# A change to a kernel

A Trainium2 kernel in raw Bass. Each change is traced through the code before it is run; then its result is given, and at the end why.

## The inputs

The reference program's inputs, by name, type and shape:

~~~text
x: float32 [64, 32, 256]
ctx_768: float32 [64, 257, 192]
mask_BxS2_bf1: bool [64, 257]
L0_xattn_Wq: float32 [256, 256]
L0_xattn_Wk: float32 [192, 256]
L0_xattn_Wv: float32 [192, 256]
L0_xattn_Wo: float32 [256, 256]
L0_attn_Wq: float32 [256, 256]
L0_attn_bq: float32 [256]
L0_attn_Wk: float32 [256, 256]
L0_attn_bk: float32 [256]
L0_attn_Wv: float32 [256, 256]
L0_attn_bv: float32 [256]
L0_ffn_Wr: float32 [256, 8]
L0_ffn_br: float32 [8]
L0_ffn_W1: float32 [8, 256, 1024]
L0_ffn_b1: float32 [8, 1024]
L0_ffn_W2: float32 [8, 1024, 512]
L0_ffn_b2: float32 [8, 512]
L0_ffn_W3: float32 [8, 512, 256]
L0_ffn_b3: float32 [8, 256]
~~~

## The kernel

This version passes the check below. Parts that the changes do not touch are left out, as marked.

~~~python
import math
from contextlib import ExitStack
import concourse.bass as bass
from concourse import mybir
F32 = mybir.dt.float32
F32R = mybir.dt.float32r
BF16 = mybir.dt.bfloat16
I32 = mybir.dt.int32
U8 = mybir.dt.uint8
ACT = mybir.ActivationFunctionType
ALU = mybir.AluOpType
AX = mybir.AxisListType
P = 128
EPS = 1e-5
MASKED = -1.0e30
def perceiver_kernel(nc, x, ctx_turned, last_turned, mask, Wq, Wk, Wv, Wo, lWq_turned, lbq, lWk_turned, lbk, lWv, lbv,
                     Wr, br, W1, b1, W2, b2, W3, b3, out):
    B, S, D = x.shape
    JM, C = ctx_turned.shape[2], Wk.shape[0]
    J = JM + 1
    HEADS, HD = 16, D // 16
    GROUPS = HEADS * S // P
# ... lines 23 to 25 left out
    BT = P // S
    TILES = B * S // P
    C2 = C - P
    E = Wr.shape[1]
# ... lines 30 to 37 left out
    HI, LO = 0, 1
    x_rows = x.rearrange("b s d -> (b s) d")
    out_rows = out.rearrange("b s d -> (b s) d")
    with ExitStack() as stack:
# ... lines 42 to 45 left out
        def over(name, place, at, shape, dt=F32):
            return nc.alloc_sbuf_tensor_at(name, shape, dt, offset=address[place] + 4 * at, align_bytes=4)
        def sem(name):
            return stack.enter_context(nc.semaphore(name))
# ... lines 50 to 55 left out
        ps_m = bank("ps_m")
# ... lines 57 to 66 left out
        ident = sb("ident", [P, P])
# ... lines 68 to 72 left out
        lw_qk = over("lw_qk", "area", place23(0, HI), [P, 2, D])
        lw_v = over("lw_v", "area", place23(0, HI) + 2 * D, [P, 2, D + 1])
        lw_turned = over("lw_turned", "area", place23(0, LO), [P, 2, 2, D])
        wq = over("wq", "area", place23(0, HI) + 6 * D, [P, 2, D])
        wo = over("wo", "area", place1(1, HI), [P, 2, D])
        wr = sb("wr", [P, 2, E])
        lbias = sb("lbias", [P, 4])
        lq_bias = sb("lq_bias", [P, 2])
# ... lines 81 to 96 left out
        xt = sb("xt", [P, D])
        xn1 = sb("xn1", [P, D])
        turned0 = over("turned0", "area", place1(1, HI) + 2 * D + BT * J, [P, 3 * P])
# ... lines 100 to 113 left out
        xn2 = sb("xn2", [P, D])
        turned4 = over("turned4", "area", place1(2, HI) + 8 * JM + 2 * GROUPS * P, [P, 4 * P])
        lqk = sb("lqk", [P, 4, P])
        lv = sb("lv", [P, D + 1])
        lprob = sb("lprob", [P, P])
# ... lines 119 to 121 left out
        x3n = sb("x3n", [P, 2 * D])
# ... lines 123 to 131 left out
        before = sb("before", [P, P], BF16)
# ... lines 133 to 139 left out
        first = sb("first", [P, TILES])
# ... lines 141 to 193 left out
        rounded = sem("rounded")
# ... lines 195 to 226 left out
        wq_in = sem("wq_in")
# ... lines 228 to 234 left out
        wv_split = sem("wv_split")
        last_step = sem("last_step")
        last_copied = sem("last_copied")
        last_in = sem("last_in")
        x_in = sem("x_in")
        xr_in = sem("xr_in")
        ctx_in = [sem(f"ctx_in{i}") for i in range(BT)]
# ... lines 242 to 247 left out
        mask_in = [sem(f"mask_in{i}") for i in range(BT)]
        k_filled = sem("k_filled")
# ... lines 250 to 256 stand in the diff
        exp_done = sem("exp_done")
        p_filled = sem("p_filled")
# ... lines 259 to 266 left out
        m_filled = sem("m_filled")
        m_emptied = sem("m_emptied")
        fused_filled = sem("fused_filled")
        fused_copied = sem("fused_copied")
        band_done = sem("band_done")
        xn1_done = sem("xn1_done")
        xn2_done = sem("xn2_done")
        x2_kept_done = sem("x2_kept_done")
        xn3_done = sem("xn3_done")
        rows_done = sem("rows_done")
        linv_done = sem("linv_done")
        lexp_done = sem("lexp_done")
# ... lines 279 to 282 left out
        waits_ended = sem("waits_ended")
        out_stored = sem("out_stored")
# ... lines 285 to 295 stand in the diff
            return T + 1 < TILES, 1 <= T <= TILES, 2 <= T <= TILES + 1
# ... lines 297 to 308 stand in the diff
            for q in range(AHEAD):
                step(q, 0, q)
            with eng.Fori(1, SLOTS // AHEAD) as run:
# ... lines 312 to 338 left out
        def _(sp):
# ... lines 340 to 344 left out
            def load_x(dst, T, s):
                sp.dma_start(dst[:, :], x_rows.rearrange("(t p) d -> t p d", p=P)[T]).then_inc(s, 16)
            load_x(xt, 0, x_in)
            sp.dma_start(wkv[:, 0, 0, :], Wk[0:P, :]).then_inc(k_in, 16)
            sp.dma_start(wkv[0:C2, 0, 1, :], Wk[P:C, :]).then_inc(k_in, 16)
            sp.dma_start(wkv[C2:P, 0, 1, :], Wk[P:C, :]).then_inc(k_in, 16)
            sp.wait_ge(mask_done, 1)
            sp.dma_start(mask_dram, mask_rows[:, :]).then_inc(mask_stored, 16)
            sp.dma_start(wkv[:, 1, 0, :], Wv[0:P, :]).then_inc(v_in, 16)
            sp.dma_start(wkv[0:C2, 1, 1, :], Wv[P:C, :]).then_inc(v_in, 16)
            sp.dma_start(wkv[C2:P, 1, 1, :], Wv[P:C, :]).then_inc(v_in, 16)
            load_ctx(0, 1)
            sp.wait_ge(mask_stored, 16)
            load_mask(0, 0)
            sp.wait_ge(xn1_done, 1)
# ... lines 360 to 364 left out
            for dst, w in ((wo, Wo), (wr, Wr)):
                sp.dma_start(dst[:, :, :], w.rearrange("(c p) n -> p c n", p=P)).then_inc(w_in, 16)
            for dst, w in ((lw_turned[:, 0, :, :], lWq_turned), (lw_turned[:, 1, :, :], lWk_turned), (lw_v[:, :, 0:D], lWv)):
                sp.dma_start(dst, w.rearrange("(c p) n -> p c n", p=P)).then_inc(w_in, 16)
            for i, w in enumerate((lbq, lbk)):
                sp.dma_start(lbias[:, 2 * i:2 * i + 2], w.rearrange("(c p) -> p c", p=P), allow_slow_non_contiguous=True).then_inc(w_in, 16)
# ... lines 371 to 379 stand in the diff
                    load_x(xr, T - 2, xr_in)
                for b in range(BT):
                    n = BT * (T - 1) + b
                    sp.wait_ge(split_done, n + 1)
                    load_ctx(T, b)
                    sp.wait_ge(s_masked, GROUPS * (n + 1))
                    load_mask(T, b)
            ahead(1)
            sp.dma_start(bias_rows[0:E * F1 // P, :], b1.rearrange("e (c p) -> (e c) p", p=P)).then_inc(bias_in, 16)
            sp.dma_start(bias_rows[E * F1 // P:, :], b2.rearrange("e (c p) -> (e c) p", p=P)).then_inc(bias_in, 16)
# ... lines 390 to 397 stand in the diff
            def load_first(e):
                sp.dma_start(w1_raw[:, e % BUFFERS1, :].rearrange("p (k n) -> p k n", n=F1),
                             W1[e].rearrange("(k p) n -> p k n", p=P)).then_inc(w1_in[e % BUFFERS1], 16)
            def load_other(e, piece):
                b, w, n = e % BUFFERS23, W2 if piece < 2 else W3, F2 if piece < 2 else D
                rows_of = slice(piece * F1 // 2, (piece + 1) * F1 // 2) if piece < 2 else slice(0, F2)
# ... lines 404 to 411 left out
            sp.wait_ge(route, ROUTED)
            for q in range(2):
                sp.wait_ge(slot_in[q], 16)
# ... lines 415 to 431 left out
        def _(pool):
# ... lines 433 to 487 left out
            def split_ctx(T, b):
                n = BT * T + b
                pool.wait_ge(split_hi, n + 1)
                g.tensor_tensor(ctx_parts[:, b % 2, 2:4, :], ctx_raw[:, b, :, :],
                                ctx_parts[:, b % 2, 0:2, :].bitcast(F32), ALU.subtract).then_inc(split_done, 1)
            def place_queries(b):
                g.tensor_tensor(qd[:, b, :, :].rearrange("p c (h s) -> p c h s", h=HP),
                                q[:, :, b * S:(b + 1) * S].unsqueeze(2).to_broadcast([P, 2, HP, S]),
                                head_mask[:, :].unsqueeze(1).unsqueeze(3).to_broadcast([P, 2, HP, S]), ALU.mult).then_inc(qd_done, 1)
            def keep_last_prob(n, k):
                pool.wait_ge(exp_done, GROUPS * (n + 1))
                pool.wait_ge(o_done, n - 1 if not (isinstance(n, int) and n < 2) else 0)
                alone(pool)
                g.tensor_copy(last_prob[:, k % 2, :], prob[:, :, JM:J].rearrange("p g o -> p (g o)")).then_inc(last_prob_kept, 1)
            def scale_of(i, t):
                pool.wait_ge(ln_moments[i], t + 1)
                alone(pool)
                g.tensor_scalar(var_eps[i][:, :], moments[i][:, 1:2], EPS, None, ALU.add).then_inc(ln_eps[i], 1)
                pool.wait_ge(ln_eps[i], t + 1)
                g.tensor_tensor(rstd[i][:, :], var_eps[i][:, :], neg_half[:, :], ALU.pow).then_inc(ln_rstd[i], 1)
            def iteration(T):
                has_q, has_out, has_local = parts(T)
                if isinstance(T, int) and T < 0:
# ... lines 511 to 517 stand in the diff
                    split_ctx(0, 1)
                    for b in range(1, BT):
                        place_queries(b)
                    shift_ctx(0, 2)
# ... lines 522 to 535 stand in the diff
                        split_ctx(*later(T, k, 2))
                    if k == 1 and has_local:
# ... lines 538 to 544 stand in the diff
                            place_queries(b)
                    if in_tiles(T) and exists(T, k + 3):
                        shift_ctx(*later(T, k, 3))
                if isinstance(T, int) and T == 1:
                    g.memset(b3_parts[:, :].bitcast(F32), 0.0).then_inc(b3_zeroed, 1)
                    g.memset(ones_r[:, :].bitcast(F32), 1.0).then_inc(b3_zeroed, 1)
                if isinstance(T, int) and T == TILES - 1:
                    pool.wait_ge(b3_zeroed, 2)
                    pool.wait_ge(b3_in, 32)
                    pool.wait_ge(last_prob_kept, B)
# ... lines 555 to 557 left out
                    g.tensor_tensor(b3_parts[32:33, :], b3_raw[32:33, :], b3_parts[32:33, :].bitcast(F32), ALU.subtract).then_inc(b3_split, 1)
# ... lines 559 to 571 left out
            def lo_xT(i):
                pool.wait_ge(xT_hi_done, i + 1)
                pool.wait_ge(xT_copied, i + 1)
                places, raw = turned_rows(i)
# ... lines 576 to 622 left out
        def _(act):
            a = nc.scalar
            def round_ctx(T, b):
# ... lines 626 to 629 left out
                a.copy(ctx_parts[:, b % 2, 0:2, :], ctx_raw[:, b, :, :]).then_inc(split_hi, 1)
            def exponentials(n, k):
                for g in range(GROUPS):
                    act.wait_ge(s_masked, GROUPS * n + g + 1)
                    a.activation(prob[:, g, :], prob[:, g, :], ACT.Exp, bias=neg_max[:, g:g + 1], scale=-1.0).then_inc(exp_done, 1)
            def copy_k(n):
                act.wait_ge(k_filled, n + 1)
                a.copy(kT[:, :, 0:JM], ps_kv[:, :].rearrange("p (c j) -> p c j", c=2)).then_inc(k_copied, 1)
            def copy_v(n, k):
                act.wait_ge(v_filled, n + 1)
                a.copy(v[:, k % 2, :, :, 0:HD], ps_kv[:, :].rearrange("p (t h e) -> p t h e", t=2, h=HEADS)).then_inc(v_copied, 1)
# ... lines 641 to 658 stand in the diff
                act.wait_ge(xn2_done, T)
                act.wait_ge(m_emptied, turn(T, 4))
                alone(act)
                a.copy(x2_kept[:, :], x2[:, :]).then_inc(x2_kept_done, 1)
            def keep_rows(T):
                act.wait_ge(xn3_done, T - 1)
                act.dma_start(rows_dram.rearrange("(t p) d -> t p d", p=P)[T - 2], x3n[:, :]).then_inc(rows_done, 16)
            def iteration(T):
                has_q, has_out, has_local = parts(T)
                if isinstance(T, int) and T < 0:
# ... lines 669 to 672 left out
                    a.activation(row_inv[:, 0:1], neg_half[:, :], ACT.Exp, bias=neg_half[:, 0:1])
                    act.dma_start(wq[:, :, :], Wq.rearrange("(c p) n -> p c n", p=P)).then_inc(wq_in, 16)
# ... lines 675 to 681 stand in the diff
                    round_ctx(0, 1)
                    copy_v(0, 0)
                    return
                for k in range(BT):
                    n = BT * T + k
                    ahead = in_tiles(T) and exists(T, k + 1)
                    if k == 0 and has_local:
                        local_exponentials(T)
                    if in_tiles(T):
                        exponentials(n, k)
                    if ahead:
# ... lines 693 to 699 stand in the diff
                        keep_x2(T)
                    if ahead:
# ... lines 702 to 705 left out
            def copy_xT(i):
                act.wait_ge(xT_filled, i + 1)
                places, raw = turned_rows(i)
                a.copy(flat3(places[HI]), ps_xT[:, 0:D]).then_inc(xT_hi_done, 1)
                a.copy(flat3(raw[:, :, :]), ps_xT[:, 0:D]).then_inc(xT_copied, 1)
            def copy_z1(i):
                for half in range(2):
                    act.wait_ge(z1_filled, 2 * i + half + 1)
                    a.copy(z1[:, half * F1 // 2:(half + 1) * F1 // 2], ps_z1[half][:, :]).then_inc(z1_copied, 1)
            def copy_y(i, q):
                act.wait_ge(y_filled, i + 1)
                alone(act)
                a.copy(y[:, q, :], ps_y[:, 0:D]).then_inc(y_copied, 1)
            def copy_z2(i):
                act.wait_ge(z2_filled, i + 1)
                a.copy(z2, ps_z2[:, :]).then_inc(z2_copied, 1)
# ... lines 722 to 779 left out
        def _(dve):
            d = nc.vector
            def f32(ap):
                return ap.bitcast(F32)
            def last_rows():
                dve.wait_ge(last_step, 1)
                d.tensor_copy(last_vT[:, :, :], ps_o[:, 0:2 * B].rearrange("p (c b) -> p c b", c=2)).then_inc(last_copied, 1)
            def moments_of(i, t, src):
                d.bn_stats(stats[i][:, :], src).then_inc(ln_stats[i], 1)
                dve.wait_ge(ln_stats[i], t + 1)
                alone(dve)
                d.bn_aggr(moments[i][:, :], stats[i][:, :]).then_inc(ln_moments[i], 1)
            def normalise(i, t, src, dst, done):
                dve.wait_ge(ln_rstd[i], t + 1)
                d.tensor_scalar(dst, src, moments[i][:, 0:1], rstd[i][:, 0:1], ALU.subtract, ALU.mult).then_inc(done, 1)
            def mask_scores(T, n, k, groups):
                dve.wait_ge(s_filled, n + 1)
                dve.wait_ge(mask_in[k], 16 * (T + 1))
                dve.wait_ge(last_prob_kept, n)
                alone(dve)
                for r in groups:
                    d.tensor_tensor_reduce(prob[:, r, :], ps_s[r][:, 0:J], mask_add[:, k, :], -(HD ** -0.5), 3.0e38,
                                           ALU.add, ALU.min, neg_max[:, r:r + 1]).then_inc(s_masked, 1)
            def finish_batch(T, k):
# ... lines 804 to 808 left out
                d.tensor_tensor(row_sum[:, :], weighed[:, :, HD:BLOCK].rearrange("p g o -> p (g o)"),
                                last_prob[:, k % 2, :], ALU.add).then_inc(sum_done, 1)
# ... lines 811 to 815 left out
                d.tensor_tensor(attn[:, k, :].rearrange("p (g e) -> p g e", e=HD), weighed[:, :, 0:HD],
                                row_inv[:, :].unsqueeze(2).to_broadcast([P, GROUPS, HD]), ALU.mult).then_inc(o_done, 1)
# ... lines 818 to 820 left out
            def middle(T, k):
                has_q, has_out, has_local = parts(T)
                if k == 0 and (has_q or has_local):
# ... lines 824 to 833 stand in the diff
                        dve.wait_ge(m_filled, turn(T, 2) + 1)
                        x3 = x3n[:, 0:D]
                        dve.wait_ge(rows_done, 16 * t)
# ... lines 837 to 843 stand in the diff
                        last = d.tensor_tensor(lv[:, :], ps_m[:, 0:D + 1], bv_rows[:, :], ALU.add)
                    if has_local:
                        last = d.tensor_tensor(logits[:, :, bass.ds(T - 2, 1)].rearrange("p e o -> p (e o)"), ps_m[:, D + E:D + 2 * E],
                                               br_rows[:, :], ALU.add)
                    last.then_inc(m_emptied, 1)
            def fuse_local_weights(k):
                if k == 2:
                    dve.wait_ge(fused_filled, 1)
                    d.tensor_copy(lw_qk[:, :, :], ps_m[:, :].rearrange("p (c n) -> p c n", c=2)).then_inc(fused_copied, 1)
                else:
                    dve.wait_ge(fused_filled, 2)
                    d.tensor_copy(lq_bias[:, :], ps_m[:, 0:2]).then_inc(fused_copied, 1)
                    d.tensor_copy(lw_v[:, :, D:D + 1].rearrange("p c o -> p (c o)"), ps_m[:, 2:4]).then_inc(fused_copied, 1)
                    d.tensor_copy(bv_rows[:, D:D + 1], ps_m[:, 4:5]).then_inc(fused_copied, 1)
            def add_input(T):
                t = T - 1
                dve.wait_ge(m_filled, turn(T, 3) + 1)
# ... lines 861 to 863 left out
                d.tensor_tensor(x2[:, :], ps_m[:, 0:D], xr[:, :], ALU.add).then_inc(m_emptied, 1)
                dve.wait_ge(m_emptied, turn(T, 3) + 1)
                moments_of(1, t, x2[:, :])
            def end(T, k):
                has_q, has_out, has_local = parts(T)
                if k == 0 and has_out:
                    dve.wait_ge(o_done, BT * T)
                    d.transpose(attn_turned[:, :, :, :].rearrange("p b c s -> p (b c s)"),
                                attn[:, :, :].rearrange("p b d -> p (b d)")).then_inc(attn_turned_done, 1)
                    dve.wait_ge(attn_turned_done, T)
                    d.tensor_tensor(attnT[:, :, :].rearrange("p c (b s) -> p c b s", b=BT),
                                    attn_turned[:, :, :, :].rearrange("p b c s -> p c b s"),
# ... lines 876 to 894 stand in the diff
                    alone(dve)
                    d.tensor_tensor_reduce(lprob[:, :], ps_m[:, 0:P], band_shifted[:, :], -(D ** -0.5), 3.0e38,
                                           ALU.add, ALU.min, lneg_max[:, 0:1]).then_inc(m_emptied, 1)
            def split_first_rows(i, done):
                d.tensor_tensor(wkv_lo[:, i, 0, :], wkv[:, i, 0, :], f32(wkv_hi[:, i, 0, :]), ALU.subtract).then_inc(done, 1)
            def split_last_rows(i, done):
                d.tensor_tensor(wkv_hi[C2:P, i, 1, :], wkv[C2:P, i, 1, :], f32(wkv_hi[C2:P, i, 1, :]), ALU.subtract).then_inc(done, 1)
            def iteration(T):
                has_q, has_out, has_local = parts(T)
                first = isinstance(T, int) and T < 0
                if first:
                    dve.wait_ge(x_in, 16)
                    moments_of(0, 0, xt[:, :])
                    dve.wait_ge(mask_bytes_in, 16)
                    d.tensor_scalar(mask_rows[:, :], mask_bytes[:, :], 1.0, -MASKED, ALU.subtract, ALU.mult).then_inc(mask_done, 1)
# ... lines 910 to 912 left out
                    middle(T, 0)
                    split_last_rows(0, wk_split)
                    dve.wait_ge(wv_rounded, 1)
                    split_first_rows(1, wv_split)
                    split_last_rows(1, wv_split)
# ... lines 918 to 950 stand in the diff
            steps = [0]
            def then(ins):
# ... lines 953 to 962 left out
            dve.wait_ge(m_emptied, turn(TILES + 1, 6) + 1)
# ... lines 964 to 1015 left out
            for first_matrix, e in EARLY + LATE:
                w, raw, buffers, w_in_buffer, ready = ((w1, w1_raw, BUFFERS1, w1_in, w1_ready) if first_matrix else
                                                      (w23, w23_raw, BUFFERS23, w23_in, w23_ready))
                b = e % buffers
                pieces = [(w_in_buffer[b], slice(0, COLS1))] if first_matrix else zip(w_in_buffer[b], PIECES)
                for n, (piece_in, columns) in enumerate(pieces):
                    dve.wait_ge(piece_in, 16 * (e // buffers + 1))
                    if not first_matrix and e == 1 and n == 0:
                        dve.wait_ge(b3_split, 1)
# ... lines 1025 to 1041 stand in the diff
            chunks = lambda hi, lo: ((0, hi, 0), (1, hi, 1), (2, hi, 0), (3, hi, 1), (0, lo, 0))
            def keys(n, buffer):
                pe.wait_ge(split_done, n + 1)
# ... lines 1045 to 1050 left out
            def values(n, buffer):
                pe.wait_ge(k_copied, n + 1)
                for jt in range(2):
                    for i, (c, w, r) in enumerate(chunks(wkv_hi, wkv_lo)):
                        last = t.matmul(ps_kv[:, jt * D:(jt + 1) * D], ctx_parts[:, buffer, c, jt * P:(jt + 1) * P], w[:, 1, r, :],
                                        start=(i == 0), stop=(i == 4))
                last.then_inc(v_filled, 1)
            def scores(n, k):
                pe.wait_ge(k_copied, n + 1)
                pe.wait_ge(qd_done, n + 1)
                pe.wait_ge(s_masked, GROUPS * n)
# ... lines 1062 to 1067 left out
            def weigh(T, k):
                n = BT * T + k
                pe.wait_ge(p_copied[0], n + 1)
                pe.wait_ge(p_copied[1], n + 1)
                pe.wait_ge(v_copied, n + 1)
                pe.wait_ge(o_done, n)
                for g in range(GROUPS):
                    for jt in range(2):
                        for h in range(HG):
                            last = t.matmul(ps_o[h * S:(h + 1) * S, g * BLOCK:(g + 1) * BLOCK],
                                            probT[:, jt, g * P + h * S:g * P + (h + 1) * S],
                                            v[:, k % 2, jt, g // 2 * 8 + h * 2 + g % 2, :], start=(jt == 0),
                                            stop=(jt == 1), skip_group_check=True)
                last.then_inc(o_filled, 1)
            def transpose_probs(n, jt):
# ... lines 1083 to 1086 left out
                for g in range(GROUPS):
                    if jt == 0:
                        pe.wait_ge(exp_done, GROUPS * n + g + 1)
                    last = t.transpose(ps_p[:, g * P:(g + 1) * P], prob[:, g, jt * P:(jt + 1) * P], ident[:, :])
                last.then_inc(p_filled, 1)
            def keep_clock(n):
                for _ in range(n):
                    t.transpose(ps_s[0][:, 0:P], ident[:, :], ident[:, :])
            def my_turn(T, e):
                pe.wait_ge(m_emptied, turn(T, e))
# ... lines 1097 to 1150 stand in the diff
                                            start=(n == 0), stop=(n == 1))
                else:
                    pe.wait_ge(fused_copied, 1)
                    for column, w, b in ((0, 1, 0), (2, 0, 2)):
                        for c in range(2):
                            for n in range(2):
                                t.matmul(ps_m[:, column + c:column + c + 1], lw_turned[:, w, n, c * P:(c + 1) * P], lbias[:, b + n:b + n + 1],
                                         start=(n == 0), stop=(n == 1))
                    for n in range(2):
                        last = t.matmul(ps_m[:, 4:5], lbias[:, n:n + 1].to_broadcast([P, P]), lbias[:, 2 + n:3 + n],
                                        start=(n == 0), stop=(n == 1))
# ... lines 1162 to 1170 stand in the diff
                    if isinstance(T, int) and T == 1:
                        pe.wait_ge(w_in, 16 * 9)
                    pe.wait_ge(attnT_done, T)
# ... lines 1174 to 1183 stand in the diff
                last.then_inc(m_filled, 1)
                if isinstance(T, int) and T >= TILES:
                    keep_clock(9)
            def last_rows():
                pe.wait_ge(last_in, 16)
                for half in range(2):
                    for c, rows_c in ((0, P), (1, C2)):
                        last = t.matmul(ps_o[:, half * B:(half + 1) * B], wkv[0:rows_c, 1, c, half * P:(half + 1) * P],
                                        last_ctxT[0:rows_c, c, :], start=(c == 0), stop=(c == 1))
                last.then_inc(last_step, 1)
            def iteration(T):
                first = isinstance(T, int) and T < 0
# ... lines 1196 to 1204 stand in the diff
                    keys(0, 0)
                    keep_clock(4)
                    return
# ... lines 1208 to 1235 stand in the diff
                        transpose_probs(n, 1)
                    if isinstance(T, int) and T == 0 and k >= 2:
                        fuse_local_weights(k)
# ... lines 1239 to 1244 left out
            t.matmul(ps_m[:, 0:n_et], before[:, :], chosen_flat, start=True, stop=True)
            t.matmul(ps_m[:, n_et:2 * n_et], ones_bf[:, :], chosen_flat, start=True, stop=True).then_inc(chosen_counted, 1)
            t.transpose(ps_s[3][:, 0:n_b], bias_rows[:, :], ident[0:n_b, 0:n_b]).then_inc(bias_turned, 1)
            for T in range(TILES):
                pe.wait_ge(rows_matched, T // 4 + 1)
# ... lines 1250 to 1256 stand in the diff
            def turn_x(i, run, q):
                pe.wait_ge(slot_in[q], 16 * (run + 1))
                pe.wait_ge(xT_copied, i)
                for c in range(2):
                    last = t.transpose(ps_xT[:, c * P:(c + 1) * P], slot_x[:, q, D + c * P:D + (c + 1) * P], ident[:, :])
                last.then_inc(xT_filled, 1)
            def layer1_half(i, e, half, products):
                places, _ = turned_rows(i)
# ... lines 1265 to 1340 left out
            def slot(i, run, q):
# ... lines 1342 to 1345 left out
                if follows(i, 2):
                    ahead = expert_of(i + 2)
# ... lines 1348 to 1389 left out
~~~

## The check

Each version is built for the chip and then run in the instruction-level simulator with its race detector on. The run must end, and the outputs must be finite and agree with the reference within bounds. A version can fail by a data race, a semaphore race, a deadlock, NaN or inf, wrong values, a read of memory that it has not written, or a refusal by the build. The simulator fills memory that was never written with NaN and refuses most reads of bytes that still belong to an earlier tile.

## Change 1, to the kernel above

~~~diff
--- before.py
+++ after.py
@@ -250,7 +250,6 @@
         k_copied = sem("k_copied")
         v_filled = sem("v_filled")
         v_copied = sem("v_copied")
-        x3_done = sem("x3_done")
         qd_done = sem("qd_done")
         s_filled = sem("s_filled")
         s_masked = sem("s_masked")
@@ -285,11 +284,13 @@
         def alone(eng):
             eng.sem_inc(waits_ended, 1)
         def turn(T, e):
-            if isinstance(T, int) and T < 1:
-                return 2 * (T + 1) + {0: 0, 2: 1}[e]
+            if isinstance(T, int) and T < 2:
+                return 2 * (T + 1) + {0: 0, 1: 1, 3: 2, 4: 3, 5: 4, 6: 5, 7: 6}[e]
             if isinstance(T, int) and T == TILES + 1:
-                return 7 * T - 3 + e // 2
-            return 7 * T - 3 + {0: 0, 3: 1, 2: 2, 4: 3, 5: 4, 6: 5, 7: 6}[e]
+                return 8 * T - 7 + {0: 0, 2: 1, 5: 2, 6: 3}[e]
+            if isinstance(T, int) and T >= TILES - 1:
+                return 7 * T + TILES - 6 + {0: 0, 3: 1, 2: 2, 4: 3, 5: 4, 6: 5, 7: 6}[e]
+            return 8 * T - 5 + {0: 0, 1: 1, 3: 2, 2: 3, 4: 4, 5: 5, 6: 6, 7: 7}[e]
         def parts(T):
             if not isinstance(T, int):
                 return True, True, True
@@ -297,12 +298,14 @@
         def over_tiles(eng, iteration):
             for T in (-1, 0, 1):
                 iteration(T)
-            with eng.Fori(2, TILES - 1) as T:
+            with eng.Fori(2, TILES - 2) as T:
                 iteration(T)
-            for T in (TILES - 1, TILES, TILES + 1):
+            for T in (TILES - 2, TILES - 1, TILES, TILES + 1):
                 iteration(T)
         def in_tiles(T):
             return not isinstance(T, int) or 0 <= T < TILES
+        def next_rows(T):
+            return 0 <= T + 2 < TILES if isinstance(T, int) else True
         def exists(T, k):
             return not isinstance(T, int) or 0 <= BT * T + k < B
         def over_slots(eng, step):
@@ -371,9 +374,9 @@
             sp.dma_start(bv_rows[:, 0:D], lbv.rearrange("(o n) -> o n", o=1).to_broadcast([P, D])).then_inc(w_in, 16)
             sp.dma_start(br_rows[:, :], br.rearrange("(o n) -> o n", o=1).to_broadcast([P, E])).then_inc(w_in, 16)
             def ahead(T):
-                if not (isinstance(T, int) and T == 1):
-                    sp.wait_ge(xn1_done, T)
-                    load_x(xt, T, x_in)
+                if not (isinstance(T, int) and T + 1 >= TILES):
+                    sp.wait_ge(xn1_done, T + 1)
+                    load_x(xt, T + 1, x_in)
                 if not (isinstance(T, int) and T < 3):
                     sp.wait_ge(m_emptied, turn(T - 2, 3) + 1)
                 if not (isinstance(T, int) and T < 2):
@@ -390,8 +393,10 @@
             for row in (0, 32):
                 sp.dma_start(b3_raw[row:row + 1, :], b3.rearrange("(o e) d -> o (e d)", o=1)).then_inc(b3_in, 16)
             ahead(2)
-            with sp.Fori(3, TILES) as T:
+            ahead(3)
+            with sp.Fori(4, TILES - 1) as T:
                 ahead(T)
+            ahead(TILES - 1)
             for T in (TILES - 2, TILES - 1):
                 sp.wait_ge(m_emptied, turn(T, 3) + 1)
                 load_x(xr, T, xr_in)
@@ -511,7 +516,7 @@
                     scale_of(0, 0)
                     shift_ctx(0, 0)
                     split_ctx(0, 0)
-                    pool.wait_ge(m_emptied, turn(T, 2) + 1)
+                    pool.wait_ge(m_emptied, turn(T, 1) + 1)
                     place_queries(0)
                     shift_ctx(0, 1)
                     scale_of(0, 1)
@@ -522,14 +527,14 @@
                     return
                 for k in range(BT):
                     n = BT * T + k
-                    if k == 0 and has_q and not (isinstance(T, int) and T == 0):
-                        scale_of(0, T + 1)
                     if k == 3 and has_out:
                         pool.wait_ge(m_emptied, turn(T, 6) + 1)
                         alone(pool)
                         g.tensor_scalar(band_shifted[:, :], band[:, :], lv[:, D:D + 1], None, ALU.add).then_inc(band_done, 1)
                     if in_tiles(T):
                         keep_last_prob(n, k)
+                    if k == 3 and next_rows(T):
+                        scale_of(0, T + 2)
                     if k == 1 and has_out:
                         scale_of(1, T - 1)
                     if in_tiles(T) and exists(T, k + 2):
@@ -538,7 +543,7 @@
                         scale_of(2, T - 2)
                     if has_q and k >= 1:
                         if k == 1:
-                            pool.wait_ge(m_emptied, turn(T, 2) + 1)
+                            pool.wait_ge(m_emptied, turn(T, 1) + 1)
                         for b in range(0 if k == 1 else k, k + 1):
                             if in_tiles(T):
                                 pool.wait_ge(s_filled, BT * T + b + 1)
@@ -641,18 +646,13 @@
             def copy_probT(n):
                 act.wait_ge(p_filled, 2 * n + 2)
                 a.copy(probT[:, 1, :], ps_p[:, :]).then_inc(p_copied[1], 1)
-            def middle(T, k):
-                has_q, has_out, has_local = parts(T)
-                if k == 1 and has_q:
-                    act.wait_ge(m_filled, turn(T, 2) + 1)
-                    if not (isinstance(T, int) and T < 0):
-                        act.wait_ge(qd_done, BT * (T + 1))
-                    if has_local:
-                        act.wait_ge(x3_done, T - 1)
-                        alone(act)
-                    a.copy(q[:, :, :].rearrange("p c s -> p (c s)"), ps_m[:, 0:2 * P]).then_inc(m_emptied, 1)
+            def copy_q(T):
+                act.wait_ge(m_filled, turn(T, 1) + 1)
+                if not (isinstance(T, int) and T < 0):
+                    act.wait_ge(qd_done, BT * (T + 1))
+                a.copy(q[:, :, :].rearrange("p c s -> p (c s)"), ps_m[:, 0:2 * P]).then_inc(m_emptied, 1)
             def local_exponentials(T):
-                act.wait_ge(m_emptied, turn(T - 1, 7) + 1)
+                act.wait_ge(m_emptied, turn(T, 0))
                 a.activation(lprob[:, :], lprob[:, :], ACT.Exp, bias=lneg_max[:, 0:1], scale=-1.0,
                              accum_out=lrow_sum[:, 0:1]).then_inc(lexp_done, 1)
             def keep_x2(T):
@@ -675,7 +675,7 @@
                     act.wait_ge(k_in, 16 * 3)
                     a.copy(wkv_hi[:, 0, :, :], wkv[:, 0, :, :]).then_inc(wk_rounded, 1)
                     round_ctx(0, 0)
-                    middle(T, 1)
+                    copy_q(T)
                     act.wait_ge(v_in, 16 * 3)
                     a.copy(wkv_hi[:, 1, :, :], wkv[:, 1, :, :]).then_inc(wv_rounded, 1)
                     copy_k(0)
@@ -693,7 +693,8 @@
                         copy_k(n + 1)
                     if in_tiles(T) and exists(T, k + 2):
                         round_ctx(*later(T, k, 2))
-                    middle(T, k)
+                    if k == 0 and has_q:
+                        copy_q(T)
                     if k == 2 and has_local:
                         keep_rows(T)
                     if k == 3 and has_out:
@@ -824,10 +825,9 @@
                     dve.wait_ge(m_filled, turn(T, 0) + 1)
                     lo, hi = (0 if has_q else 2 * P), (3 * P if has_local else 2 * P)
                     d.tensor_copy(turned0[:, lo:hi], ps_m[:, lo:hi]).then_inc(m_emptied, 1)
-                if k == 2 and (has_out or has_local):
+                if k == 2 and has_out:
                     dve.wait_ge(m_filled, turn(T, 4) + 1)
-                    lo, hi = (0 if has_out else 2 * P), (4 * P if has_local else 2 * P)
-                    d.tensor_copy(turned4[:, lo:hi], ps_m[:, lo:hi]).then_inc(m_emptied, 1)
+                    d.tensor_copy(turned4[:, 0:2 * P], ps_m[:, 0:2 * P]).then_inc(m_emptied, 1)
                 if k == 1 and has_local:
                         t = T - 2
                         dve.wait_ge(linv_done, t + 1)
@@ -837,7 +837,7 @@
                         dve.wait_ge(x2_kept_done, t + 1)
                         alone(dve)
                         d.scalar_tensor_tensor(out=x3, in0=ps_m[:, 2 * P:4 * P], scalar=lrow_inv[:, 0:1], in1=x2_kept[:, :],
-                                               op0=ALU.mult, op1=ALU.add).then_inc(x3_done if has_q else m_emptied, 1)
+                                               op0=ALU.mult, op1=ALU.add).then_inc(m_emptied, 1)
                 if k == 3 and (has_out or has_local):
                     dve.wait_ge(m_filled, turn(T, 6) + 1)
                     if has_out:
@@ -876,19 +876,20 @@
                                     last_vT[:, :, bass.ds(BT * (T - 1), BT)].unsqueeze(3).to_broadcast([P, 2, BT, S]),
                                     ALU.add).then_inc(attnT_done, 1)
                 if k == 1 and has_local:
-                    if has_q:
-                        dve.wait_ge(x3_done, T - 1)
-                    else:
-                        dve.wait_ge(m_emptied, turn(T, 2) + 1)
+                    dve.wait_ge(m_emptied, turn(T, 2) + 1)
                     moments_of(2, T - 2, x3n[:, 0:D])
                 if k == 1 and has_out:
                     normalise(1, T - 1, x2[:, :], xn2[:, :], xn2_done)
-                if k == 2 and has_out:
+                if k == 2 and (has_out or has_local):
                     if isinstance(T, int) and T == 1:
                         dve.wait_ge(w_in, 16 * 9)
                     dve.wait_ge(m_filled, turn(T, 5) + 1)
-                    d.tensor_tensor(lqk[:, 0:2, :], ps_m[:, 0:2 * P].rearrange("p (w s) -> p w s", w=2),
-                                    lq_bias[:, :].unsqueeze(2).to_broadcast([P, 2, P]), ALU.add).then_inc(m_emptied, 1)
+                    if has_out:
+                        last = d.tensor_tensor(lqk[:, 0:2, :], ps_m[:, 0:2 * P].rearrange("p (w s) -> p w s", w=2),
+                                               lq_bias[:, :].unsqueeze(2).to_broadcast([P, 2, P]), ALU.add)
+                    if has_local:
+                        last = d.tensor_copy(turned4[:, 2 * P:4 * P], ps_m[:, 2 * P:4 * P])
+                    last.then_inc(m_emptied, 1)
                 if k == 3 and has_out:
                     dve.wait_ge(m_filled, turn(T, 7) + 1)
                     dve.wait_ge(band_done, T)
@@ -918,33 +919,42 @@
                     return
                 for k in range(BT):
                     n = BT * T + k
-                    if k == 0 and has_q:
-                        dve.wait_ge(x_in, 16 * (T + 2))
-                        moments_of(0, T + 1, xt[:, :])
-                    if k == 2 and has_local:
-                        normalise(2, T - 2, x3n[:, 0:D], x3n[:, D:2 * D], xn3_done)
+                    opening = isinstance(T, int) and T == 0 and k == 0
+                    if opening:
+                        dve.wait_ge(x_in, 32)
+                        moments_of(0, 1, xt[:, :])
                     if k == 1 and has_local:
                         dve.wait_ge(lexp_done, T - 1)
                         d.reciprocal(lrow_inv[:, :], lrow_sum[:, :]).then_inc(linv_done, 1)
+                    at = 3 if opening else 2
                     if in_tiles(T):
-                        mask_scores(T, n, k, range(3))
+                        mask_scores(T, n, k, range(at))
                     if k == 2:
                         middle(T, k)
-                    if k == 0 and has_q:
-                        normalise(0, T + 1, xt[:, :], xn1[:, :], xn1_done)
+                    if opening:
+                        normalise(0, 1, xt[:, :], xn1[:, :], xn1_done)
                     if in_tiles(T):
-                        mask_scores(T, n, k, range(3, 4))
+                        mask_scores(T, n, k, range(at, GROUPS))
+                    if k == 0:
+                        middle(T, k)
+                    if k == 2 and has_local:
+                        normalise(2, T - 2, x3n[:, 0:D], x3n[:, D:2 * D], xn3_done)
                     if k == 1 and has_out:
                         add_input(T)
                     if isinstance(T, int) and T == 0 and k == 0:
                         last_rows()
                     if not first and exists(T, k - 1) and not (isinstance(T, int) and BT * T + k > B):
                         finish_batch(T if k else T - 1, (k - 1) % BT)
-                    if k != 2:
+                    if k % 2:
                         middle(T, k)
+                    if k == 3 and next_rows(T):
+                        dve.wait_ge(x_in, 16 * (T + 3))
+                        moments_of(0, T + 2, xt[:, :])
                     if in_tiles(T):
                         copy_probT(n)
                     end(T, k)
+                    if k == 3 and next_rows(T):
+                        normalise(0, T + 2, xt[:, :], xn1[:, :], xn1_done)
                     if isinstance(T, int) and T == 0 and k >= 2:
                         fuse_local_weights(k)
             over_tiles(dve, iteration)
@@ -1025,17 +1035,19 @@
                     early = (e, None if first_matrix else n) in ROUNDED_EARLY
                     if early:
                         dve.wait_ge(early_rounded, ROUNDED_EARLY.index((e, None if first_matrix else n)) + 1)
-                    quarter = (columns.stop - columns.start) // 4
-                    for at in range(columns.start, columns.stop, quarter):
-                        part = slice(at, at + quarter)
+                    for at in range(columns.start, columns.stop, 512):
+                        part = slice(at, at + 512)
                         if not early:
                             d.tensor_copy(w[:, b, HI, part], raw[:, b, part]).then_inc(rounded, 1)
                             k += 1
                             dve.wait_ge(rounded, k)
-                        d.tensor_tensor(w[:, b, LO, part], raw[:, b, part], f32(w[:, b, HI, part]), ALU.subtract).then_inc(rounded, 1)
-                        k += 1
-                        dve.wait_ge(rounded, k)
-                    dve.sem_inc(ready, 1)
+                        last = d.tensor_tensor(w[:, b, LO, part], raw[:, b, part], f32(w[:, b, HI, part]), ALU.subtract)
+                        if at + 512 == columns.stop:
+                            last.then_inc(ready, 1)
+                        elif early:
+                            last.then_inc(rounded, 1)
+                            k += 1
+                            dve.wait_ge(rounded, k)
         @block.tensor
         def _(pe):
             t = nc.tensor
@@ -1097,54 +1109,52 @@
             def middle(T, k):
                 has_q, has_out, has_local = parts(T)
                 last = None
-                if k == 0 and (has_q or has_local):
-                    my_turn(T, 0)
-                    if isinstance(T, int) and T == 1:
-                        pe.wait_ge(fused_copied, 4)
-                    if has_q:
-                        pe.wait_ge(xn1_done, T + 2)
-                        for c in range(2):
-                            last = t.transpose(ps_m[:, c * P:(c + 1) * P], xn1[:, c * P:(c + 1) * P], ident[:, :])
-                    if has_local:
-                        pe.wait_ge(lexp_done, T - 1)
-                        last = t.transpose(ps_m[:, 2 * P:3 * P], lprob[:, :], ident[:, :])
-                if k == 1 and (has_q or has_local):
+                if k == 0 and has_local:
+                    if not has_q:
+                        my_turn(T, 0)
+                    pe.wait_ge(lexp_done, T - 1)
+                    last = t.transpose(ps_m[:, 2 * P:3 * P], lprob[:, :], ident[:, :])
+                if k == 1 and has_local:
                     my_turn(T, 2)
-                    if isinstance(T, int) and T < 0:
-                        pe.wait_ge(wq_in, 16)
-                    if has_q:
-                        for half in range(2):
-                            for c in range(2):
-                                last = t.matmul(ps_m[:, half * P:(half + 1) * P], wq[:, c, half * P:(half + 1) * P],
-                                                turned0[:, c * P:(c + 1) * P], start=(c == 0), stop=(c == 1))
-                    if has_local:
-                        last = t.matmul(ps_m[:, 2 * P:4 * P], turned0[:, 2 * P:3 * P], lv[:, 0:D], start=True, stop=True)
-                if k == 2 and (has_out or has_local):
+                    last = t.matmul(ps_m[:, 2 * P:4 * P], turned0[:, 2 * P:3 * P], lv[:, 0:D], start=True, stop=True)
+                if k == 2 and has_out:
                     my_turn(T, 4)
-                    if has_out:
-                        pe.wait_ge(xn2_done, T)
-                        for c in range(2):
-                            last = t.transpose(ps_m[:, c * P:(c + 1) * P], xn2[:, c * P:(c + 1) * P], ident[:, :])
-                    if has_local:
-                        pe.wait_ge(xn3_done, T - 1)
-                        for c in range(2):
-                            last = t.transpose(ps_m[:, (2 + c) * P:(3 + c) * P], x3n[:, D + c * P:D + (c + 1) * P], ident[:, :])
-                if k == 3 and (has_out or has_local):
-                    my_turn(T, 6)
-                    if has_out:
-                        for c in range(2):
-                            last = t.matmul(ps_m[:, 0:D + 1], turned4[:, c * P:(c + 1) * P], lw_v[:, c, :], start=(c == 0), stop=(c == 1))
-                    if has_local:
-                        for c in range(2):
-                            last = t.matmul(ps_m[:, D + E:D + 2 * E], turned4[:, (2 + c) * P:(3 + c) * P], wr[:, c, :], start=(c == 0), stop=(c == 1))
+                    pe.wait_ge(xn2_done, T)
+                    for c in range(2):
+                        last = t.transpose(ps_m[:, c * P:(c + 1) * P], xn2[:, c * P:(c + 1) * P], ident[:, :])
+                if k == 3 and has_out:
+                    for c in range(2):
+                        last = t.matmul(ps_m[:, 0:D + 1], turned4[:, c * P:(c + 1) * P], lw_v[:, c, :], start=(c == 0), stop=(c == 1))
                 if last is not None:
                     last.then_inc(m_filled, 1)
                     if isinstance(T, int) and T >= TILES:
                         keep_clock(9)
+            def turn_next_rows(T):
+                _, _, has_local = parts(T)
+                my_turn(T, 0)
+                pe.wait_ge(xn1_done, T + 2)
+                for c in range(2):
+                    last = t.transpose(ps_m[:, c * P:(c + 1) * P], xn1[:, c * P:(c + 1) * P], ident[:, :])
+                if not has_local:
+                    last.then_inc(m_filled, 1)
+            def queries(T):
+                my_turn(T, 1)
+                for half in range(2):
+                    for c in range(2):
+                        last = t.matmul(ps_m[:, half * P:(half + 1) * P], wq[:, c, half * P:(half + 1) * P],
+                                        turned0[:, c * P:(c + 1) * P], start=(c == 0), stop=(c == 1))
+                last.then_inc(m_filled, 1)
+            def router_logits(T):
+                _, has_out, _ = parts(T)
+                my_turn(T, 6)
+                for c in range(2):
+                    last = t.matmul(ps_m[:, D + E:D + 2 * E], turned4[:, (2 + c) * P:(3 + c) * P], wr[:, c, :], start=(c == 0), stop=(c == 1))
+                if not has_out:
+                    last.then_inc(m_filled, 1)
             def fuse_local_weights(k):
                 if k == 2:
                     pe.wait_ge(w_in, 16 * 9)
-                    pe.wait_ge(m_emptied, turn(0, 2) + 1)
+                    pe.wait_ge(m_emptied, turn(0, 1) + 1)
                     for c in range(2):
                         for n in range(2):
                             last = t.matmul(ps_m[:, c * D:(c + 1) * D], lw_turned[:, 0, n, c * P:(c + 1) * P], lw_turned[:, 1, n, :],
@@ -1162,9 +1172,7 @@
                 last.then_inc(fused_filled, 1)
             def end(T, k):
                 has_q, has_out, has_local = parts(T)
-                if not has_out:
-                    return
-                if k == 0:
+                if not (has_out or k == 2 and has_local):
                     return
                 my_turn(T, 2 * k + 1)
                 if k == 1:
@@ -1174,10 +1182,15 @@
                     for c in range(2):
                         last = t.matmul(ps_m[:, 0:D], attnT[:, c, :], wo[:, c, :], start=(c == 0), stop=(c == 1))
                 if k == 2:
-                    for half in range(2):
+                    if has_out:
+                        for half in range(2):
+                            for c in range(2):
+                                last = t.matmul(ps_m[:, half * P:(half + 1) * P], lw_qk[:, c, half * P:(half + 1) * P],
+                                                turned4[:, c * P:(c + 1) * P], start=(c == 0), stop=(c == 1))
+                    if has_local:
+                        pe.wait_ge(xn3_done, T - 1)
                         for c in range(2):
-                            last = t.matmul(ps_m[:, half * P:(half + 1) * P], lw_qk[:, c, half * P:(half + 1) * P],
-                                            turned4[:, c * P:(c + 1) * P], start=(c == 0), stop=(c == 1))
+                            last = t.transpose(ps_m[:, (2 + c) * P:(3 + c) * P], x3n[:, D + c * P:D + (c + 1) * P], ident[:, :])
                 if k == 3:
                     for c in range(2):
                         last = t.matmul(ps_m[:, 0:P], lqk[:, c, :], turned4[:, c * P:(c + 1) * P], start=(c == 0), stop=(c == 1))
@@ -1196,9 +1209,9 @@
                 if first:
                     pe.wait_ge(consts, 3)
                     keep_clock(16)
-                    middle(T, 0)
+                    turn_next_rows(T)
                     keep_clock(10)
-                    middle(T, 1)
+                    queries(T)
                     keep_clock(3)
                     pe.wait_ge(consts, 6)
                     pe.wait_ge(wk_split, 2)
@@ -1208,28 +1221,35 @@
                 for k in range(BT):
                     n = BT * T + k
                     ahead = in_tiles(T) and exists(T, k + 1)
+                    has_q, has_out, has_local = parts(T)
                     if in_tiles(T):
                         scores(n, k)
-                    if isinstance(T, int) and T == 0 and k == 0:
-                        pe.wait_ge(wv_split, 2)
-                        values(0, 0)
-                        last_rows()
-                    if isinstance(T, int) and T == 0 and k == 1:
-                        pe.wait_ge(last_copied, 1)
-                    if not first and exists(T, k - 1) and not (isinstance(T, int) and BT * T + k > B):
-                        weigh(T if k else T - 1, (k - 1) % BT)
+                    if k == 0 and has_q and not (isinstance(T, int) and T == 0):
+                        turn_next_rows(T)
                     if k == 1:
                         end(T, k)
-                    if k > 1:
+                    if k == 2:
+                        middle(T, k)
+                    if k == 3 and has_local:
+                        router_logits(T)
+                    elif k == 3 and has_out:
+                        my_turn(T, 6)
+                    if exists(T, k - 1) and not (isinstance(T, int) and BT * T + k > B):
+                        weigh(T if k else T - 1, (k - 1) % BT)
+                    if k == 3 or k == 0:
                         middle(T, k)
                     if ahead:
                         keys(n + 1, (k + 1) % 2)
-                    if k < 2:
+                    if k == 0 and isinstance(T, int) and T == 0:
+                        turn_next_rows(T)
+                    if k == 1:
                         middle(T, k)
                     if k > 1:
                         end(T, k)
                     if in_tiles(T):
                         transpose_probs(n, 0)
+                    if k == 0 and has_q:
+                        queries(T)
                     if ahead:
                         values(n + 1, (k + 1) % 2)
                     if in_tiles(T):
@@ -1250,7 +1270,7 @@
                 last = t.matmul(ps_m[:, 0:2 * SLOTS], in_row[:, T, :], in_slot_tokens[:, T, :, :].rearrange("p w s -> p (w s)"),
                                 start=(T == 0), stop=(T == TILES - 1))
             last.then_inc(tokens_found, 1)
-            keep_clock(20)
+            keep_clock(34)
             PRODUCTS = ((HI, HI), (HI, LO), (LO, HI))
             def weight(w, buffer, part, at, n):
                 return w[:, bass.ds(buffer, 1), part, at:at + n].rearrange("p o n -> p (o n)")
~~~

### Trace

1. The hunks in order.
- Semaphores: `x3_done` is deleted.
- `turn`: it is renumbered to eight turns of ps_m in a middle tile, with entry 1 for queries and entry 2 for the local weighted sum.
- `over_tiles`: the loop is `Fori(2, TILES - 2)`, with TILES-2 unrolled. `next_rows(T)` is new.
- sync: `ahead(T)` loads xt for tile T+1, and the peeled calls change.
- pool: `scale_of(0, T + 2)` moves to k == 3, and the query waits use `turn(T, 1)`.
- act: `middle` becomes `copy_q`, called at k == 0. `local_exponentials` waits for `turn(T, 0)`.
- vector: turned4 is filled in two parts, x3 increments `m_emptied`, LN0 moves to k == 3, the mask group ranges change, and the weight-split chunks become 512 wide with the `rounded`/`ready` increments moved.
- tensor: `middle` is split into `turn_next_rows`, `queries` and `router_logits`. `end` takes the xn3 transposes. The loop body is reordered. In the body the lines `pe.wait_ge(wv_split, 2)`, `values(0, 0)`, `last_rows()` and `pe.wait_ge(last_copied, 1)` are removed, and `pe.wait_ge(fused_copied, 4)` goes with the old `middle`.
- tail: `keep_clock(34)`.

2. `turn` by numbers. T=-1 gives 0 and 1. T=0 gives 2 and 3. T=1 uses `2 * (T + 1)` = 4, so its entries 0,1,3,4,5,6,7 are 4 to 10. T=2 starts at 8*2-5 = 11, and its eight entries end at 18; T=3 starts at 19. T=TILES-1 starts at 7T+TILES-6 = 8*TILES-13, which equals 8T-5 and so joins on; its seven entries end at 8*TILES-7. T=TILES starts at 8*TILES-6 and ends at 8*TILES. T=TILES+1 starts at 8*TILES+1. The numbers are consecutive.

3. Does any call use a missing key? At T=0, `queries` uses 1 and `turn_next_rows` uses 0, both present; `end` returns, as has_out and has_local are false. At T=1 key 2 is needed only with has_local, which is false. At T=TILES+1 the keys are 0, 2, 5 and 6, all present. No Python error arises here.

4. Increments of `m_filled` per turn. For a middle tile, `turn_next_rows` leaves the increment to `middle(T, 0)`, whose lprob transpose carries it. In k == 3, `router_logits` leaves it to `middle(T, 3)` when has_out. At TILES+1 the router increments by itself. Each turn gets one increment, matching the vector and act waits.

5. The removed start-up block on the tensor queue. Who now calls `values(0, 0)`? The printed opening branch (T=-1) issues `turn_next_rows(T)`, `queries(T)`, then `keys(0, 0)`, `keep_clock(4)`, `return`. In the loop the only remaining call is `values(n + 1, (k + 1) % 2)`, which at T=0, k=0 is `values(1, 1)`. So no printed line issues `values(0, 0)`. The six lines 1239 to 1244 are left out, but they are unchanged, and in the passing code the printed block already made this start-up call.

6. What waited on it? In act, T=-1 ends with `round_ctx(0, 1)` and `copy_v(0, 0)`. The latter does `act.wait_ge(v_filled, n + 1)`, thus v_filled >= 1. The only increment shown is `last.then_inc(v_filled, 1)` in `values`. The first one would now come from `values(1, 1)`.

7. Can `values(1, 1)` be reached? The tensor order at T=0, k=0 is `scores(0, 0)`, no weigh (`exists(0, -1)` is false), `middle(0, 0)` empty, `keys(1, 1)`, `turn_next_rows(0)`, `transpose_probs(0, 0)`, `queries(0)`, `values(1, 1)`. `scores` needs k_copied 1, which act gave by `copy_k(0)` before `copy_v(0, 0)`. `transpose_probs(0, 0)` has `pe.wait_ge(exp_done, GROUPS * n + g + 1)`, thus exp_done >= 1. Only `exponentials(0, 0)` on act raises exp_done, and it stands after `copy_v(0, 0)` in act's in-order stream. Act waits for v_filled, and the tensor engine needs exp_done before it can reach `values(1, 1)`: a closed cycle. `values(1, 1)` also needs k_copied 2, from `copy_k(1)` on act, equally behind. Whatever `keys(1, 1)` waits on in its left-out lines, nothing there can raise v_filled.

8. The vector queue has a second dead wait. At T=0, k=0 it calls `last_rows()`, whose `dve.wait_ge(last_step, 1)` is met only by the tensor engine's `last.then_inc(last_step, 1)` inside its own `last_rows`. That function keeps its definition but has lost its only printed call. So last_step stays 0 even if step 7 were set aside, and vector never reaches `finish_batch`, `copy_probT` or any later tile.

9. Could a race appear earlier? Before the stall, vector runs `moments_of(0, 1, xt)`, after x_in 32. `normalise(0, 1, ...)` writes xn1; its tensor readers of T=-1 finished before m_filled 1, which vector's `middle(-1, 0)` waited for. `turn_next_rows(0)` writes ps_m after m_emptied 2, which follows `copy_q(-1)`. Then `middle(0, 0)` reads ps_m after m_filled 3. These are ordered.

10. The lost `fused_copied` 4 wait. At T=1, `turn_next_rows(1)` writes ps_m after m_emptied 4 and xn1_done 3. The normalise that gives xn1_done 3 precedes vector's `fuse_local_weights(3)`, which still reads `ps_m[:, 0:2]`, `ps_m[:, 2:4]` and `ps_m[:, 4:5]`. Nothing printed orders those reads against the transposes. The Trainium skill's PSUM page says two engines on the same bank and quadrant at once raise a collision. This is a genuine second fault, but vector halts at T=0, k=0, so it is never met.

11. Others, briefly. The x3 write feeds `m_emptied` at turn 2, and act's `copy_q` is a separate turn, so dropping `x3_done` leaves no orphan wait in the printed lines. The 512-wide chunk loop still increments `ready` once per piece. In it, a non-early middle chunk's subtraction carries no increment, and there k rises only with the copies, so the count k agrees.

12. Weighing. The missing `values(0, 0)` and `last_rows()` stall act, tensor and vector in tile 0 on every schedule, ahead of the ps_m race of step 10. The forecast is a deadlock.

Verdict before the run: it deadlocks (chance of passing: 3 in 100).

### Result

The version failed with a data race.

~~~text
RaceCondition: Single-core race (core 0)
READ(wq_56) without proper synchronization with prior op WRITE(wq_56) that updates wq_in to 16, but this READ only waited on wq_in >= 0. The prior op is SDMA packets on HWDGE queue of Activation (qActDynamicHW) engines 0,1,2,3,4,5,6,7,8,9,10,11,12,13,14,15 (#3 on engine 0).
Prior Instruction I-1361 : ACT DMACopy out=[dt.float32@wq_56_set:[[512, 128], [256, 2], [1, 256]]] in=[dt.float32@in_L0_xattn_Wq_dram_set:[[256, 128], [32768, 2], [1, 256]]] queue=qActDynamicHW mode=Copy oob_is_err=True cce_op=AluOpType.bypass single_packet=False ant_dge_precooked=True  update:S[wq_in]+=16
Current Instruction I-4877 :  PE Matmult wait:S[m_emptied]>=1 out=[dt.float32@ps_m_set:[[512, 128], [1, 128]]] in=[dt.float32@turned0_64_set:[[384, 128], [1, 128]], dt.float32@wq_56_set:[[512, 128], [1, 128]]] start_tensor_calc=True stop_tensor_calc=False tile_size=(128, 128) tile_position=(0, 0) 
~~~

## Trying a fix

The PE matmul reads `wq` after waiting only for m_emptied >= 1; its wait for wq_in is 0, while act's DMA of Wq raises wq_in to 16. The matmul is `queries(-1)`, whose `my_turn(T, 1)` asks for `turn(-1, 1)` = 1. That count reports vector's copy of `turned0` and says nothing of Wq. The change dropped `pe.wait_ge(wq_in, 16)` with the old `middle`. The repair needs that wait before the first product; `queries` is the first reader. The same slip stands at other printed places: the waits for wv_split 2, last_copied 1 and fused_copied 4, and the calls `values(0, 0)` and `last_rows()`, as steps 5 to 8 and 10 found. They return at tile 0, and the fused_copied wait now belongs in `turn_next_rows(1)`.

~~~diff
--- before.py
+++ after.py
@@ -1133,4 +1133,6 @@
                 _, _, has_local = parts(T)
                 my_turn(T, 0)
+                if isinstance(T, int) and T == 1:
+                    pe.wait_ge(fused_copied, 4)
                 pe.wait_ge(xn1_done, T + 2)
                 for c in range(2):
@@ -1140,4 +1142,6 @@
             def queries(T):
                 my_turn(T, 1)
+                if isinstance(T, int) and T < 0:
+                    pe.wait_ge(wq_in, 16)
                 for half in range(2):
                     for c in range(2):
@@ -1225,4 +1229,10 @@
                     if in_tiles(T):
                         scores(n, k)
+                    if isinstance(T, int) and T == 0 and k == 0:
+                        pe.wait_ge(wv_split, 2)
+                        values(0, 0)
+                        last_rows()
+                    if isinstance(T, int) and T == 0 and k == 1:
+                        pe.wait_ge(last_copied, 1)
                     if k == 0 and has_q and not (isinstance(T, int) and T == 0):
                         turn_next_rows(T)
~~~

The wq_in wait orders the DMA of Wq before its first reader. `values(0, 0)` frees act's `copy_v(0, 0)`, `last_rows()` frees vector, and fused_copied 4 follows tensor's own work of tile 0, so no added wait closes a cycle. `turn` stays consecutive. The remaining risks are left-out waits and the 512-wide weight chunks, whose middle subtractions carry no increment and rest on vector's own order before `ready`. A pass is more likely than not. Chance of passing: 82 in 100.

The patched version passed the check.

The run confirms the patched version under the check, though it was not run on a chip. The patch cures the race and keeps the reordering; the hunks for tile 0 and for `fused_copied` 4 were not tested alone. Steps 5 to 8 did not find the lost wv_split and last_copied waits; step 1 only lists them. "whose middle subtractions carry no increment" is false for early pieces: `elif early:` has `last.then_inc(rounded, 1)`.

## Why change 1 failed

The rule is the Trainium skill's DMA page: only the full 16 means that all data has landed, so here the matmul that reads `wq` had to be ordered after that count, by its own wait or through a chain of others. Before the change, `pe.wait_ge(wq_in, 16)` under T < 0 gave the query matmuls that order, and later tiles followed in the same queue. A chip could otherwise multiply by stale `wq` bytes. `keep_clock` delays might hide this but order nothing (chip not run).

The trace in hindsight. Step 9 went wrong. Asking "Could a race appear earlier?", it checked `xt`, `xn1` and `ps_m` and ended "These are ordered." The other operand of the T=-1 matmul, `wq`, was never matched to its load. Step 1 had already gone astray: among the removed waits it listed `pe.wait_ge(fused_copied, 4)` but not `pe.wait_ge(wq_in, 16)`, a printed minus line in the same old `middle`. Searching `wq_in` in the printed lines of the new code shows an increment and no wait.

Steps 5 to 8 hold on the printed lines, but no run showed that stall alone: the race lies in T=-1, before it. Step 12 rightly put the stall ahead of the race of step 10, but its forecast left out this earlier race.

Step 10's second fault is likewise sound on paper and was not shown by a run. The patched version does not have it, since `turn_next_rows` waits for `fused_copied` 4 at T=1.

Step 11's "once per piece" assumes widths that are multiples of 512.

To carry over. When a function is split and its waits are deleted with it, list every removed wait and find what now gives its order before each moved access, starting with the earliest iteration. Trace each matmul operand back to the instruction or DMA that writes it, and check that a wait, or a chain of waits, orders the read after that write.
